# A change to a kernel

A Trainium2 kernel in Tile for eight cores. Each change is traced through the code before it is run; then its result is given, and at the end why.

## The inputs

From the reference program:

~~~python
kernel_name = 'mk_adj_resnorm_d2_adj_r2_e39ee8'
~~~

The reference program's inputs, by name, type and shape, before any split over the cores:

~~~text
x: bfloat16 [4096, 128]
adj: bfloat16 [4096, 4096]
L0_gnn_d_list: bfloat16 [3, 4096]
L0_gnn_weight: bfloat16 [128, 128]
L0_gnn_filt: bfloat16 [3, 4096]
L0_gnn_bias: bfloat16 [128]
L1_gnn_W_in: bfloat16 [128, 128]
L1_gnn_W_out: bfloat16 [128, 128]
~~~

## The kernel

This version passes the check below.

~~~python
from contextlib import ExitStack
import concourse.bass as bass
from concourse import mybir
from concourse.replica_groups import get_cc_xor_peer_info
from concourse.masks import make_identity
F32 = mybir.dt.float32
BF = mybir.dt.bfloat16
ACTF = mybir.ActivationFunctionType
ALU = mybir.AluOpType
AX = mybir.AxisListType
ET = mybir.EngineType
GROUPS = [list(range(8))]
EPS = 1e-5
def input_shard_spec():
    return {}
def kernel(tc, ins, outs):
    nc = tc.nc
    x, adj = ins["x"], ins["adj"]
    w0, wi, wo = ins["L0_gnn_weight"], ins["L1_gnn_W_in"], ins["L1_gnn_W_out"]
    dl, fl, bias = ins["L0_gnn_d_list"], ins["L0_gnn_filt"], ins["L0_gnn_bias"]
    out = outs[0]
    adj_own = adj.rearrange("(q c b a e) j -> c q b a e j", q=4, c=8, b=2, a=32, e=2)
    x_own = x.rearrange("(q c b a e) f -> c q a b (e f)", q=4, c=8, b=2, a=32, e=2)
    x_all = x.rearrange("(q w a e) f -> q a w (e f)", q=4, w=16, a=32, e=2)
    dl_own = dl.rearrange("r (q c s) -> c (r q) s", q=4, c=8)
    fl_own = fl.rearrange("r (q c s) -> c (r q) s", q=4, c=8)
    out_v = out.rearrange("(q c b a e) f -> b q a c (e f)", q=4, c=8, b=2, a=32, e=2)
    with (
        tc.sbuf_pool(name="sb", bufs=1) as sb,
        tc.sbuf_pool(name="tmp", bufs=3) as tmp,
        tc.psum_pool(name="ps", bufs=1) as ps,
    ):
        def bank(n, shape=(128, 512), dt=F32):
            return ps.tile(list(shape), dt, name=f"bank{n}", tag=f"bank{n}")
        L = [
            [sb.tile([128, 4, 1024 // n], BF, name=f"L{k}_{g}") for g in range(n)] for k, n in enumerate((2, 2, 2, 2))
        ]
        fill = sb.tile([128, 512], BF, name="fill")
        AT = sb.tile([128, 16, 16, 32], F32, name="AT")
        AN = [[sb.tile([128, 2, 2048], BF, name=f"AN{h}_{b}") for b in range(2)] for h in range(2)]
        X = sb.tile([128, 16, 258], BF, name="X")
        XO = sb.tile([128, 4, 128], BF, name="XO")
        Tm = [sb.tile([128, 128], BF, name=f"Tm{k}") for k in range(4)]
        Tall = [sb.tile([128, 8, 128], BF, name=f"Tall{k}") for k in range(4)]
        X1b = [sb.tile([128, 130], BF, name=f"X1b{k}") for k in range(4)]
        X1T = [sb.tile([128, 2, 128], BF, name=f"X1T{h}") for h in range(2)]
        Ym = [sb.tile([128, 2, 128], BF, name=f"Ym{h}") for h in range(2)]
        Yall = [sb.tile([128, 8, 2, 128], BF, name=f"Yall{h}") for h in range(2)]
        Qp = [sb.tile([128, 8, 128], BF, name=f"Qp{q}") for q in range(4)]
        Qall = [sb.tile([128, 8, 128], BF, name=f"Qall{q}") for q in range(4)]
        QT = sb.tile([128, 4, 4, 32], BF, name="QT")
        W0 = sb.tile([128, 128], BF, name="W0")
        WI = sb.tile([128, 128], BF, name="WI")
        WO = sb.tile([128, 128], BF, name="WO")
        wo_rows = sb.tile([128, 128], BF, name="wo_rows")
        wo_last = sb.tile([128, 128], BF, name="wo_last")
        BI = sb.tile([1, 128], BF, name="BI")
        ones1 = sb.tile([1, 128], BF, name="ones1")
        ones12 = sb.tile([12, 1], F32, name="ones12")
        ident = sb.tile([128, 128], BF, name="ident")
        D = sb.tile([12, 128], BF, name="D")
        FL = sb.tile([12, 128], BF, name="FL")
        V = sb.tile([12, 128], F32, name="V")
        V2 = sb.tile([12, 2, 2, 4, 32], F32, name="V2")
        M4 = sb.tile([12, 4], F32, name="M4")
        S = sb.tile([128, 4], F32, name="S")
        G = [sb.tile([128, 256], BF, name=f"G{h}") for h in range(2)]
        gx = sb.tile([128, 4, 128], F32, name="gx")
        kd = sb.tile([128, 4, 128], BF, name="kd")
        eps = sb.tile([128, 1], F32, name="eps")
        dmy = sb.tile([128, 1], F32, name="dmy")
        dg = sb.tile([128, 4, 2], F32, name="dg")
        rowdeg = sb.tile([128, 4], F32, name="rowdeg")
        epsd = sb.tile([128, 4], F32, name="epsd")
        ratio = sb.tile([128, 4], F32, name="ratio")
        Fm = [sb.tile([128, 2, 128], BF, name=f"Fm{b}") for b in range(2)]
        Fall = [sb.tile([128, 8, 2, 128], BF, name=f"Fall{b}") for b in range(2)]
        ATb = AT[:].rearrange("p w k c -> p w (k c)").bitcast(BF).rearrange("p w (i e) -> p w e i", e=2)
        def safe_deg(dst, deg):
            n = deg.shape[-1]
            z = tmp.tile([128, n], F32, name=f"z{n}")
            nc.vector.tensor_scalar(out=z[:], in0=deg, scalar1=0.0, scalar2=None, op0=ALU.is_le)
            nc.vector.scalar_tensor_tensor(out=dst, in0=deg, scalar=0.0, in1=z[:], op0=ALU.max, op1=ALU.add)
        def layernorm(srcs, dsts, eps_of, on_act, before_act=None):
            n = len(srcs)
            st = [tmp.tile([128, 6], F32, name=f"st{m}") for m in range(n)]
            mv = [tmp.tile([128, 2], F32, name=f"mv{m}") for m in range(n)]
            sd = [tmp.tile([128, 1], F32, name=f"sd{m}") for m in range(n)]
            rs = [tmp.tile([128, 1], F32, name=f"rs{m}") for m in range(n)]
            nm = tmp.tile([128, 1], F32, name="nm")
            for m in range(n):
                nc.vector.bn_stats(out=st[m][:], in_=srcs[m])
            for m in range(n):
                nc.vector.bn_aggr(out=mv[m][:], in_=st[m][:])
                nc.scalar.activation(out=sd[m][:], in_=mv[m][:, 1:2], func=ACTF.Sqrt, bias=eps_of[m])
            for m in range(n):
                nc.vector.reciprocal(out=rs[m][:], in_=sd[m][:])
                if m in on_act:
                    nc.vector.scalar_tensor_tensor(
                        out=nm[:], in0=mv[m][:, 0:1], scalar=-1.0, in1=rs[m][:], op0=ALU.mult, op1=ALU.mult
                    )
                    if before_act:
                        before_act()
                    nc.scalar.activation(
                        out=dsts[m], in_=srcs[m], func=ACTF.Identity, scale=rs[m][:], bias=nm[:]
                    )
                else:
                    nc.vector.tensor_scalar(
                        out=dsts[m],
                        in0=srcs[m],
                        scalar1=mv[m][:, 0:1],
                        scalar2=rs[m][:],
                        op0=ALU.subtract,
                        op1=ALU.mult,
                    )
        with ExitStack() as stack:
            stack.enter_context(
                tc.manual_schedule(engines={ET.PE, ET.DVE, ET.Activation, ET.SP, ET.Pool})
            )
            nc.vector.memset(X[:, :, 0:1], 1.0)
            nc.vector.memset(X[:, :, 257:258], 1.0)
            nc.vector.memset(eps[:], EPS)
            for q in range(4):
                nc.scalar.dma_start(out=X[32 * q : 32 * q + 32, :, 1:257], in_=x_all[q])
            nc.gpsimd.memset(fill[:], 0.0)
            for b in range(2):
                nc.vector.memset(Fall[b][:], 0.0)
            cc = stack.enter_context(
                tc.collective(
                    replica_groups=GROUPS,
                    shared_outs=[t[:] for t in (*Tall, *Yall, *Qall, *Fall)],
                    sems=14,
                )
            )
            sems = cc.sems
            n_sent = [0]
            def send(dst, src, **pattern):
                sem = sems[n_sent[0]]
                n_sent[0] += 1
                inc = cc.remote_dma_broadcast_einops(dst[:], src, remote_sem=sem, **pattern)
                cc.wait_inc(sem, inc, acquire=[dst[:]])
            def keep_warm(n, b):
                junk = bank(b)
                for _ in range(n):
                    nc.tensor.matmul(junk[:], lhsT=fill[:, 0:128], rhs=fill[:], start=True, stop=True)
            def to_rank0(arm, r):
                chip = arm.logical - arm.logical % 8
                return get_cc_xor_peer_info(chip + r, r, node_id_4=arm.node_id_4)
            def gather(pairs):
                mine = sems[n_sent[0] : n_sent[0] + len(pairs)]
                n_sent[0] += len(pairs)
                for arm in tc.SwitchCoreId([ET.Pool]):
                    me = arm.logical % 8
                    peer = to_rank0(arm, me)
                    for (dst, src), sem in zip(pairs, mine):
                        cc.remote_dma(
                            dst[:, me],
                            src[:],
                            remote_sem=sem,
                            pid=peer.peer_pid,
                            routing_id=peer.peer_routing_id,
                            dma_engine_mask=peer.peer_dma_mask,
                        )
                    if me == 0:
                        inc = sum(to_rank0(arm, r).peer_dma_mask.bit_count() for r in range(8))
                        for (dst, src), sem in zip(pairs, mine):
                            cc.wait_inc(sem, inc, acquire=[dst[:]])
            pid_s = nc.sync.partition_id()
            nc.sync.dma_start(out=D[:], in_=dl_own[bass.ds(pid_s, 1)].rearrange("o r s -> (o r) s"))
            nc.sync.dma_start(out=FL[:], in_=fl_own[bass.ds(pid_s, 1)].rearrange("o r s -> (o r) s"))
            def load_cols(k):
                n = 1024 // len(L[k])
                for g, tile in enumerate(L[k]):
                    for q in range(4):
                        j0 = 1024 * q + n * g
                        nc.sync.dma_start(
                            out=tile[32 * q : 32 * q + 32, :, :],
                            in_=adj_own[bass.ds(pid_s, 1), :, k // 2, :, k % 2, j0 : j0 + n].rearrange(
                                "o q a j -> a (o q) j"
                            ),
                        )
            load_cols(0)
            nc.scalar.activation(out=dmy[:], in_=eps[:], func=ACTF.Sqrt, bias=eps[:])
            for k in (1, 2, 3):
                load_cols(k)
            def load_rows(h, b, q):
                nc.sync.dma_start(
                    out=AN[h][b][32 * q : 32 * q + 32, :, :],
                    in_=adj_own[bass.ds(pid_s, 1), q, b, :, :, 2048 * h : 2048 * h + 2048].rearrange(
                        "o a e j -> (o a) e j"
                    ),
                )
            for q in range(4):
                load_rows(0, 0, q)
            make_identity(nc, ident[:])
            pid_g = nc.gpsimd.partition_id()
            nc.gpsimd.dma_start(out=BI[:], in_=bias[:].unsqueeze(0))
            nc.gpsimd.tensor_copy(
                out=XO[:].rearrange("p (b e) f -> p b (e f)", b=2), in_=X[:, bass.ds(2 * pid_g, 2), 1:257]
            )
            nc.vector.memset(ones1[:], 1.0)
            nc.vector.memset(ones12[:], 1.0)
            for k in range(4):
                nc.vector.memset(X1b[k][:, 0:1], 1.0)
            nc.vector.tensor_reduce(
                out=M4[:], in_=ident[0:12, 0:12].rearrange("p (r q) -> p q r", r=3), axis=AX.X, op=ALU.add
            )
            nc.vector.tensor_tensor(out=V[:], in0=D[:], in1=D[:], op=ALU.mult)
            nc.vector.tensor_tensor(out=V[:], in0=V[:], in1=FL[:], op=ALU.mult)
            for q in range(4):
                nc.vector.tensor_scalar(
                    out=V2[:, :, :, q, :],
                    in0=V[:].rearrange("p (b a e) -> p b e a", b=2, e=2),
                    scalar1=M4[:, q : q + 1],
                    scalar2=None,
                    op0=ALU.mult,
                )
            keep_warm(12, 4)
            sps = bank(2, (128, 4))
            for k in range(4):
                nc.tensor.matmul(
                    sps[:, k : k + 1],
                    lhsT=V2[:, k // 2, k % 2].rearrange("p q a -> p (q a)"),
                    rhs=ones12[:],
                    start=True,
                    stop=True,
                )
            nc.vector.tensor_copy(out=S[:], in_=sps[:])
            keep_warm(4, 4)
            ups = [None, None]
            n_mm = [0, 0]
            def pass2(k, lo, hi, cores=range(8)):
                h = lo // 256
                if ups[h] is None:
                    ups[h] = bank(2 + 2 * h, (128, 256))
                for c in cores:
                    nc.tensor.matmul(
                        ups[h][:, lo - 256 * h : hi - 256 * h],
                        lhsT=Tall[k][:, c, :],
                        rhs=ATb[:, 2 * c + k // 2, k % 2, lo:hi],
                        start=(n_mm[h] == 0),
                        stop=(k == 3 and c == 7),
                        skip_group_check=True,
                    )
                    n_mm[h] += 1
            def pass1(k, acc, w0, w1):
                for w in range(w0, w1):
                    for e in range(2):
                        nc.tensor.matmul(
                            acc[:, e : e + 129],
                            lhsT=ATb[:, w, e, 128 * k : 128 * k + 128],
                            rhs=X[:, w, 129 * e : 129 * e + 129],
                            skip_group_check=True,
                            start=(w == 0 and e == 0),
                            stop=(w == 15 and e == 1),
                        )
            def col_slice(k, j0):
                n = 1024 // len(L[k])
                return L[k][j0 // n][:, :, j0 % n : j0 % n + 256]
            acc = None
            zps = [bank(n, (128, 128)) for n in (3, 5, 6, 7)]
            for k in range(4):
                for wq in range(4):
                    nc.vector.transpose(
                        out=AT[:, 4 * wq : 4 * wq + 4, 4 * k : 4 * k + 4, :].rearrange("p w k c -> p k w c"),
                        in_=col_slice(k, 256 * wq)
                        .bitcast(F32)
                        .rearrange("p q (w a) -> p q w a", a=32),
                    )
                acc = bank(k % 2)
                if k == 0:
                    pass1(k, acc, 0, 4)
                    keep_warm(1, 4)
                    pass1(k, acc, 4, 8)
                    for m in range(4):
                        nc.tensor.matmul(zps[m][:], lhsT=ident[:], rhs=XO[:, m, :], start=True, stop=False)
                    pass1(k, acc, 8, 16)
                elif k == 1:
                    pass1(k, acc, 0, 16)
                elif k == 2:
                    pass2(0, 0, 128)
                    pass1(k, acc, 0, 8)
                    pass2(0, 128, 256)
                    pass1(k, acc, 8, 16)
                else:
                    pass2(0, 256, 384)
                    pass2(1, 0, 256)
                    pass1(k, acc, 0, 8)
                    pass2(1, 256, 384, range(2))
                    pass1(k, acc, 8, 12)
                    pass2(1, 256, 384, range(2, 4))
                    pass1(k, acc, 12, 16)
                if k == 0:
                    for m in range(4):
                        nc.tensor.matmul(zps[m][:], lhsT=ones1[:], rhs=BI[:], start=False, stop=False)
                nc.scalar.activation(out=Tm[k][:], in_=acc[:, 1:129], func=ACTF.Copy, scale=S[:, k : k + 1])
                send(Tall[k], Tm[k][:], repeat="R p f -> S p R f")
                if k == 2:
                    nc.gpsimd.dma_start(out=W0[:], in_=w0[:, :])
                nc.scalar.copy(out=dg[:, k, :], in_=acc[:, 0:258].rearrange("p (t s) -> p s t", s=129)[:, 0, :])
            nc.gpsimd.dma_start(out=WI[:], in_=wi[:, :])
            nc.gpsimd.dma_start(out=wo_rows[1:128, :], in_=wo[0:127, :])
            nc.gpsimd.dma_start(out=wo_rows[0:1, :], in_=wo[127:128, :])
            nc.gpsimd.dma_start(out=wo_last[:], in_=wo[127, :].partition_broadcast(128))
            nc.scalar.copy(out=AN[0][1][0:32, 0, 0:1], in_=Tm[3][0:32, 0:1])
            for q in range(4):
                load_rows(0, 1, q)
            for b in range(2):
                for q in range(4):
                    load_rows(1, b, q)
            pass2(1, 256, 384, range(4, 8))
            pass2(0, 384, 512)
            pass2(1, 384, 512, range(4))
            pass2(2, 0, 256)
            pass2(3, 0, 256)
            pass2(1, 384, 512, range(4, 8))
            def evac_update(h):
                nc.scalar.copy(out=G[h][:], in_=ups[h][:])
            def add_update(h):
                for m in range(2):
                    nc.tensor.matmul(
                        zps[2 * h + m][:], lhsT=G[h][:, 128 * m : 128 * m + 128], rhs=W0[:], start=False, stop=True
                    )
            def x1(h, before_act=None):
                layernorm(
                    [zps[2 * h + m][:] for m in range(2)], [X1b[2 * h + m][:, 1:129] for m in range(2)], [eps[:]] * 2, (1,), before_act
                )
            evac_update(0)
            pass2(2, 256, 384, range(3))
            add_update(0)
            pass2(2, 256, 384, range(3, 8))
            pass2(2, 384, 512)
            pass2(3, 256, 512)
            x1(0, lambda: evac_update(1))
            U = {}
            unit_bank = (0, 1, 2, 5, 4, 6, 0, 1)
            def p3out(us, ks):
                for k in ks:
                    for u in us:
                        if k == 0:
                            U[u] = bank(unit_bank[u])
                        nc.tensor.matmul(
                            U[u][:],
                            lhsT=X1b[k][:, 0:128],
                            rhs=AN[u // 4][k // 2][:, k % 2, 512 * (u % 4) : 512 * (u % 4) + 512].rearrange(
                                "p (c a e) -> p c e a", a=32, e=2
                            ),
                            start=(k == 0),
                            stop=(k == 3),
                        )
            def p3out_send(q):
                for m in range(2):
                    (nc.vector.tensor_copy if m and q < 3 else nc.scalar.copy)(
                        out=Qp[q][:, 4 * m : 4 * m + 4, :], in_=U[2 * q + m][:].rearrange("p (c j) -> p c j", c=4)
                    )
                send(Qall[q], Qp[q][:], rearrange="R p S f -> S p R f")
            def y_transpose(h):
                tp = bank(3 + 4 * h, (128, 2, 128), BF)
                for m in range(2):
                    nc.tensor.transpose(tp[:, m, :], X1b[2 * h + m][:, 1:129], ident[:])
                (nc.vector.tensor_copy if h else nc.scalar.copy)(out=X1T[h][:], in_=tp[:])
            def y_mul(h):
                yp = bank(3 + 4 * h, (128, 2, 128))
                for m in range(2):
                    nc.tensor.matmul(yp[:, m, :], lhsT=X1T[h][:, m, :], rhs=WI[:], start=True, stop=True)
                (nc.vector.tensor_copy if h else nc.scalar.copy)(out=Ym[h][:], in_=yp[:])
            def y_send(h):
                send(Yall[h], Ym[h][:], repeat="R p k f -> S p R k f")
            def qsum(q, k0=0, k1=4):
                with nc.allow_low_precision(reason="the sum is a bf16 matmul operand"):
                    nc.vector.tensor_reduce(
                        out=QT[:, k0:k1, q, :],
                        in_=Qall[q][:, :, 32 * k0 : 32 * k1].rearrange("p r (k a) -> p k a r", a=32),
                        axis=AX.X,
                        op=ALU.add,
                    )
            p3out((0, 1), (0,))
            add_update(1)
            x1(1)
            dgs = tmp.tile([128, 4], F32, name="dgs")
            nc.vector.tensor_reduce(out=dgs[:], in_=dg[:], axis=AX.X, op=ALU.add)
            safe_deg(rowdeg[:], dgs[:])
            nc.vector.scalar_tensor_tensor(
                out=epsd[:], in0=rowdeg[:], scalar=EPS, in1=rowdeg[:], op0=ALU.mult, op1=ALU.mult
            )
            p3out((2, 3), (0,))
            p3out((0, 1, 2, 3), (1,))
            y_transpose(0)
            p3out((0, 1, 2, 3), (2,))
            y_mul(0)
            y_transpose(1)
            p3out((0, 1), (3,))
            p3out_send(0)
            y_send(0)
            p3out((2, 3), (3,))
            p3out_send(1)
            y_mul(1)
            p3out((4, 5), (0,))
            y_send(1)
            p3out((6, 7), (0,))
            p3out((4, 5, 6, 7), (1,))
            qsum(0)
            nc.gpsimd.tensor_tensor(out=WO[:], in0=wo_rows[:], in1=wo_last[:], op=ALU.subtract)
            for u in range(4, 8):
                p3out((u,), (2, 3))
                if u % 2:
                    p3out_send(u // 2)
            for k in range(4):
                nc.scalar.activation(out=gx[:, k, :], in_=X1b[k][:, 1:129], func=ACTF.Copy, scale=rowdeg[:, k : k + 1])
            def part_out(k0):
                for k in (k0, k0 + 1):
                    if k not in cds:
                        cds[k] = bank(0, (128, 2)) if k == k0 else cds[k0]
                        ops[k] = bank((4, 1)[k0 // 2], (128, 2, 128)) if k == k0 else ops[k0]
                    nc.tensor.matmul(
                        cds[k][:, k - k0 : k - k0 + 1],
                        lhsT=QT[:, k].rearrange("f q a -> f (q a)"),
                        rhs=ident[:, 0:1],
                        start=True,
                        stop=True,
                    )
                for k in (k0, k0 + 1):
                    nc.tensor.matmul(
                        ops[k][:, k - k0, :],
                        lhsT=QT[:, k].rearrange("f q a -> f (q a)"),
                        rhs=WO[:],
                        start=True,
                        stop=True,
                    )
            cds, ops = {}, {}
            def degree_ratio(k0):
                cg = tmp.tile([128, 2], F32, name="cg")
                cr = tmp.tile([128, 2], F32, name="cr")
                safe_deg(cg[:], cds[k0][:])
                nc.vector.reciprocal(out=cr[:], in_=cg[:])
                nc.vector.tensor_tensor(
                    out=ratio[:, k0 : k0 + 2], in0=rowdeg[:, k0 : k0 + 2], in1=cr[:], op=ALU.mult
                )
            accs = [None] * 4
            n_in = [0] * 4
            def p3in(k, k2s):
                if accs[k] is None:
                    accs[k] = bank((2, 5, 3, 7)[k], (128, 128))
                for k2 in k2s:
                    for c in range(8):
                        nc.tensor.matmul(
                            accs[k][:],
                            lhsT=ATb[:, 2 * c + k2 // 2, k2 % 2, 128 * k : 128 * k + 128],
                            rhs=Yall[k2 // 2][:, c, k2 % 2, :],
                            start=(n_in[k] == 0),
                            stop=(n_in[k] == 32),
                        )
                        n_in[k] += 1
            def p3in_rest(k):
                nc.tensor.matmul(accs[k][:], lhsT=ident[:], rhs=kd[:, k, :], start=False, stop=(n_in[k] == 32))
                n_in[k] += 1
            def kd_sum(k):
                nc.vector.scalar_tensor_tensor(
                    out=kd[:, k, :],
                    in0=ops[k][:, k % 2, :],
                    scalar=ratio[:, k : k + 1],
                    in1=gx[:, k, :],
                    op0=ALU.mult,
                    op1=ALU.add,
                )
            ln = {}
            def ln_stats(k):
                st = tmp.tile([128, 6], F32, name="fst")
                mv = tmp.tile([128, 2], F32, name="fmv")
                sd = tmp.tile([128, 1], F32, name="fsd")
                ln[k] = st, mv, sd
                nc.vector.bn_stats(out=st[:], in_=accs[k][:])
            def ln_sd(k):
                st, mv, sd = ln[k]
                nc.vector.bn_aggr(out=mv[:], in_=st[:])
                nc.scalar.activation(out=sd[:], in_=mv[:, 1:2], func=ACTF.Sqrt, bias=epsd[:, k : k + 1])
            def ln_apply(k, on_act):
                st, mv, sd = ln[k]
                rs = tmp.tile([128, 1], F32, name="frs")
                nc.vector.reciprocal(out=rs[:], in_=sd[:])
                dst = Fm[k // 2][:, k % 2, :]
                if on_act:
                    nm = tmp.tile([128, 1], F32, name="fnm")
                    nc.vector.scalar_tensor_tensor(
                        out=nm[:], in0=mv[:, 0:1], scalar=-1.0, in1=rs[:], op0=ALU.mult, op1=ALU.mult
                    )
                    nc.scalar.activation(out=dst, in_=accs[k][:], func=ACTF.Identity, scale=rs[:], bias=nm[:])
                else:
                    nc.vector.tensor_scalar(
                        out=dst, in0=accs[k][:], scalar1=mv[:, 0:1], scalar2=rs[:], op0=ALU.subtract, op1=ALU.mult
                    )
            qsum(1)
            qsum(2, 0, 2)
            qsum(2, 2, 4)
            qsum(3, 0, 2)
            p3in(0, (0, 1))
            p3in(1, (0, 1))
            p3in(0, (2, 3))
            p3in(1, (2, 3))
            part_out(0)
            degree_ratio(0)
            kd_sum(0)
            kd_sum(1)
            qsum(3, 2, 4)
            p3in(2, (0, 1, 2))
            p3in_rest(0)
            p3in_rest(1)
            p3in(2, (3,))
            ln_stats(0)
            ln_stats(1)
            ln_sd(0)
            ln_sd(1)
            part_out(2)
            ln_apply(0, True)
            ln_apply(1, False)
            degree_ratio(2)
            kd_sum(2)
            kd_sum(3)
            p3in(3, (0, 1, 2))
            p3in_rest(2)
            p3in_rest(3)
            ln_stats(2)
            ln_sd(2)
            p3in(3, (3,))
            ln_apply(2, True)
            ln_stats(3)
            ln_sd(3)
            ln_apply(3, False)
            gather(list(zip(Fall, Fm)))
            for h in range(2):
                for q in range(4):
                    (nc.scalar if h and q % 2 else nc.sync).dma_start(
                        out=out_v[h, q], in_=Fall[h][32 * q : 32 * q + 32, :, :, :].rearrange("p c e f -> p c (e f)")
                    )
~~~

## The check

Each version is built for the chip and then run in the instruction-level simulator with its race detector on. The run must end, and the outputs must be finite and agree with the reference within bounds. A version can fail by a data race, a semaphore race, a deadlock, NaN or inf, wrong values, a read of memory that it has not written, or a refusal by the build. The simulator fills memory that was never written with NaN and refuses most reads of bytes that still belong to an earlier tile. Tile gives a tile its slot at its first write; tiles of one tag take their slots in the order in which the code first writes them, while other ready work may be reordered; a deadlock over slots is found when the kernel is built.

## Change 1, to the kernel above

~~~diff
--- before.py
+++ after.py
@@ -73,8 +73,11 @@
         rowdeg = sb.tile([128, 4], F32, name="rowdeg")
         epsd = sb.tile([128, 4], F32, name="epsd")
         ratio = sb.tile([128, 4], F32, name="ratio")
-        Fm = [sb.tile([128, 2, 128], BF, name=f"Fm{b}") for b in range(2)]
-        Fall = [sb.tile([128, 8, 2, 128], BF, name=f"Fall{b}") for b in range(2)]
+        FA = sb.tile([128, 2, 128], BF, name="FA")
+        FB = [sb.tile([128, 128], BF, name=f"FB{u}") for u in range(2)]
+        FA_all = sb.tile([128, 8, 2, 128], BF, name="FA_all")
+        FB_all = [sb.tile([64, 8, 2, 128], BF, name=f"FB_all{u}") for u in range(2)]
+        epsu = sb.tile([128, 2], F32, name="epsu")
         ATb = AT[:].rearrange("p w k c -> p w (k c)").bitcast(BF).rearrange("p w (i e) -> p w e i", e=2)
         def safe_deg(dst, deg):
             n = deg.shape[-1]
@@ -123,12 +126,12 @@
             for q in range(4):
                 nc.scalar.dma_start(out=X[32 * q : 32 * q + 32, :, 1:257], in_=x_all[q])
             nc.gpsimd.memset(fill[:], 0.0)
-            for b in range(2):
-                nc.vector.memset(Fall[b][:], 0.0)
+            for t in (FA_all, *FB_all):
+                nc.vector.memset(t[:], 0.0)
             cc = stack.enter_context(
                 tc.collective(
                     replica_groups=GROUPS,
-                    shared_outs=[t[:] for t in (*Tall, *Yall, *Qall, *Fall)],
+                    shared_outs=[t[:] for t in (*Tall, *Yall, *Qall, FA_all, *FB_all)],
                     sems=14,
                 )
             )
@@ -146,25 +149,26 @@
             def to_rank0(arm, r):
                 chip = arm.logical - arm.logical % 8
                 return get_cc_xor_peer_info(chip + r, r, node_id_4=arm.node_id_4)
-            def gather(pairs):
-                mine = sems[n_sent[0] : n_sent[0] + len(pairs)]
-                n_sent[0] += len(pairs)
+            def gather(parts):
+                mine = sems[n_sent[0] : n_sent[0] + len(parts)]
+                n_sent[0] += len(parts)
                 for arm in tc.SwitchCoreId([ET.Pool]):
                     me = arm.logical % 8
                     peer = to_rank0(arm, me)
-                    for (dst, src), sem in zip(pairs, mine):
-                        cc.remote_dma(
-                            dst[:, me],
-                            src[:],
-                            remote_sem=sem,
-                            pid=peer.peer_pid,
-                            routing_id=peer.peer_routing_id,
-                            dma_engine_mask=peer.peer_dma_mask,
-                        )
+                    for (dst, moves), sem in zip(parts, mine):
+                        for to, src in moves(me):
+                            cc.remote_dma(
+                                to,
+                                src,
+                                remote_sem=sem,
+                                pid=peer.peer_pid,
+                                routing_id=peer.peer_routing_id,
+                                dma_engine_mask=peer.peer_dma_mask,
+                            )
                     if me == 0:
                         inc = sum(to_rank0(arm, r).peer_dma_mask.bit_count() for r in range(8))
-                        for (dst, src), sem in zip(pairs, mine):
-                            cc.wait_inc(sem, inc, acquire=[dst[:]])
+                        for (dst, moves), sem in zip(parts, mine):
+                            cc.wait_inc(sem, inc * len(moves(0)), acquire=[dst[:]])
             pid_s = nc.sync.partition_id()
             nc.sync.dma_start(out=D[:], in_=dl_own[bass.ds(pid_s, 1)].rearrange("o r s -> (o r) s"))
             nc.sync.dma_start(out=FL[:], in_=fl_own[bass.ds(pid_s, 1)].rearrange("o r s -> (o r) s"))
@@ -383,6 +387,11 @@
             nc.vector.scalar_tensor_tensor(
                 out=epsd[:], in0=rowdeg[:], scalar=EPS, in1=rowdeg[:], op0=ALU.mult, op1=ALU.mult
             )
+            for u in range(2):
+                for e in range(2):
+                    nc.sync.dma_start(
+                        out=epsu[64 * e : 64 * e + 64, u : u + 1], in_=epsd[64 * u : 64 * u + 64, 2 + e : 3 + e]
+                    )
             p3out((2, 3), (0,))
             p3out((0, 1, 2, 3), (1,))
             y_transpose(0)
@@ -410,7 +419,7 @@
             def part_out(k0):
                 for k in (k0, k0 + 1):
                     if k not in cds:
-                        cds[k] = bank(0, (128, 2)) if k == k0 else cds[k0]
+                        cds[k] = bank((0, 6)[k0 // 2], (128, 2)) if k == k0 else cds[k0]
                         ops[k] = bank((4, 1)[k0 // 2], (128, 2, 128)) if k == k0 else ops[k0]
                     nc.tensor.matmul(
                         cds[k][:, k - k0 : k - k0 + 1],
@@ -428,16 +437,32 @@
                         stop=True,
                     )
             cds, ops = {}, {}
-            def degree_ratio(k0):
-                cg = tmp.tile([128, 2], F32, name="cg")
-                cr = tmp.tile([128, 2], F32, name="cr")
-                safe_deg(cg[:], cds[k0][:])
-                nc.vector.reciprocal(out=cr[:], in_=cg[:])
-                nc.vector.tensor_tensor(
-                    out=ratio[:, k0 : k0 + 2], in0=rowdeg[:, k0 : k0 + 2], in1=cr[:], op=ALU.mult
-                )
+            def degree_ratio():
+                deg = [cds[k0][:] for k0 in (0, 2)]
+                z, g, r = ([tmp.tile([128, 2], F32, name=f"c{v}{m}") for m in range(2)] for v in "zgr")
+                for step in range(4):
+                    for m in range(2):
+                        if step == 0:
+                            nc.vector.tensor_scalar(out=z[m][:], in0=deg[m], scalar1=0.0, scalar2=None, op0=ALU.is_le)
+                        elif step == 1:
+                            nc.vector.scalar_tensor_tensor(
+                                out=g[m][:], in0=deg[m], scalar=0.0, in1=z[m][:], op0=ALU.max, op1=ALU.add
+                            )
+                        elif step == 2:
+                            nc.vector.reciprocal(out=r[m][:], in_=g[m][:])
+                        else:
+                            nc.vector.tensor_tensor(
+                                out=ratio[:, 2 * m : 2 * m + 2],
+                                in0=rowdeg[:, 2 * m : 2 * m + 2],
+                                in1=r[m][:],
+                                op=ALU.mult,
+                            )
             accs = [None] * 4
             n_in = [0] * 4
+            def own_rows(k, w, e):
+                if k < 2:
+                    return ATb[:, w, e, 128 * k : 128 * k + 128]
+                return ATb[:, w, e, 256:512].rearrange("p (b m) -> p b m", b=2)[:, :, 64 * (k - 2) : 64 * (k - 2) + 64]
             def p3in(k, k2s):
                 if accs[k] is None:
                     accs[k] = bank((2, 5, 3, 7)[k], (128, 128))
@@ -445,14 +470,28 @@
                     for c in range(8):
                         nc.tensor.matmul(
                             accs[k][:],
-                            lhsT=ATb[:, 2 * c + k2 // 2, k2 % 2, 128 * k : 128 * k + 128],
+                            lhsT=own_rows(k, 2 * c + k2 // 2, k2 % 2),
                             rhs=Yall[k2 // 2][:, c, k2 % 2, :],
                             start=(n_in[k] == 0),
                             stop=(n_in[k] == 32),
+                            skip_group_check=True,
                         )
                         n_in[k] += 1
             def p3in_rest(k):
-                nc.tensor.matmul(accs[k][:], lhsT=ident[:], rhs=kd[:, k, :], start=False, stop=(n_in[k] == 32))
+                if k < 2:
+                    nc.tensor.matmul(
+                        accs[k][:], lhsT=ident[:], rhs=kd[:, k, :], start=False, stop=(n_in[k] == 32), skip_group_check=True
+                    )
+                else:
+                    for e in range(2):
+                        nc.tensor.matmul(
+                            accs[k][64 * e : 64 * e + 64, :],
+                            lhsT=ident[:, 64 * (k - 2) : 64 * (k - 2) + 64],
+                            rhs=kd[:, 2 + e, :],
+                            start=False,
+                            stop=(n_in[k] == 32),
+                            skip_group_check=True,
+                        )
                 n_in[k] += 1
             def kd_sum(k):
                 nc.vector.scalar_tensor_tensor(
@@ -473,12 +512,12 @@
             def ln_sd(k):
                 st, mv, sd = ln[k]
                 nc.vector.bn_aggr(out=mv[:], in_=st[:])
-                nc.scalar.activation(out=sd[:], in_=mv[:, 1:2], func=ACTF.Sqrt, bias=epsd[:, k : k + 1])
+                nc.scalar.activation(out=sd[:], in_=mv[:, 1:2], func=ACTF.Sqrt, bias=(epsd[:, k : k + 1] if k < 2 else epsu[:, k - 2 : k - 1]))
             def ln_apply(k, on_act):
                 st, mv, sd = ln[k]
                 rs = tmp.tile([128, 1], F32, name="frs")
                 nc.vector.reciprocal(out=rs[:], in_=sd[:])
-                dst = Fm[k // 2][:, k % 2, :]
+                dst = FA[:, k, :] if k < 2 else FB[k - 2][:]
                 if on_act:
                     nm = tmp.tile([128, 1], F32, name="fnm")
                     nc.vector.scalar_tensor_tensor(
@@ -490,45 +529,49 @@
                         out=dst, in0=accs[k][:], scalar1=mv[:, 0:1], scalar2=rs[:], op0=ALU.subtract, op1=ALU.mult
                     )
             qsum(1)
-            qsum(2, 0, 2)
-            qsum(2, 2, 4)
+            qsum(2)
             qsum(3, 0, 2)
+            qsum(3, 2, 4)
             p3in(0, (0, 1))
             p3in(1, (0, 1))
             p3in(0, (2, 3))
             p3in(1, (2, 3))
             part_out(0)
-            degree_ratio(0)
+            p3in(2, (0,))
+            part_out(2)
+            degree_ratio()
+            p3in(2, (1, 2))
             kd_sum(0)
             kd_sum(1)
-            qsum(3, 2, 4)
-            p3in(2, (0, 1, 2))
             p3in_rest(0)
             p3in_rest(1)
+            kd_sum(2)
             p3in(2, (3,))
             ln_stats(0)
             ln_stats(1)
             ln_sd(0)
             ln_sd(1)
-            part_out(2)
+            kd_sum(3)
+            p3in(3, (0,))
+            p3in_rest(2)
+            p3in_rest(3)
+            p3in(3, (1, 2, 3))
             ln_apply(0, True)
             ln_apply(1, False)
-            degree_ratio(2)
-            kd_sum(2)
-            kd_sum(3)
-            p3in(3, (0, 1, 2))
-            p3in_rest(2)
-            p3in_rest(3)
             ln_stats(2)
             ln_sd(2)
-            p3in(3, (3,))
             ln_apply(2, True)
             ln_stats(3)
             ln_sd(3)
             ln_apply(3, False)
-            gather(list(zip(Fall, Fm)))
-            for h in range(2):
-                for q in range(4):
-                    (nc.scalar if h and q % 2 else nc.sync).dma_start(
-                        out=out_v[h, q], in_=Fall[h][32 * q : 32 * q + 32, :, :, :].rearrange("p c e f -> p c (e f)")
-                    )
+            def unit_moves(u):
+                return lambda me: [(FB_all[u][:, me, e, :], FB[u][64 * e : 64 * e + 64, :]) for e in range(2)]
+            gather(
+                [(FA_all, lambda me: [(FA_all[:, me], FA[:])])] + [(FB_all[u], unit_moves(u)) for u in range(2)]
+            )
+            for h, q, src in [(0, q, FA_all[32 * q : 32 * q + 32]) for q in range(4)] + [
+                (1, q, FB_all[q // 2][32 * (q % 2) : 32 * (q % 2) + 32]) for q in range(4)
+            ]:
+                (nc.scalar if h and q % 2 else nc.sync).dma_start(
+                    out=out_v[h, q], in_=src.rearrange("p c e f -> p c (e f)")
+                )
~~~

### Trace

1. Hunks in order.
 - `Fm`/`Fall` become `FA`, `FB[u]`, `FA_all`, `FB_all[u]` (64 partitions) and `epsu`.
 - The memsets and `shared_outs` follow the new names.
 - `gather` takes a list of moves per destination and multiplies the waited increment.
 - Four SP DMAs fill `epsu` from `epsd`.
 - `cds[2]` moves from bank 0 to bank 6.
 - `degree_ratio` treats both halves in lockstep, with tags `cz0` to `cr1`.
 - `own_rows` gives `p3in` a split stationary operand for k of 2 and 3; `p3in_rest` writes 64-partition halves for them.
 - `ln_sd` and `ln_apply` read `epsu` and write `FB`.
 - The tail is reordered, and the output DMAs read `FA_all`/`FB_all`.

2. Semaphore count. `send` runs four times for `Tall`, twice for `Yall`, four times for `Qall`: 10. `gather` now takes `len(parts)` = 3, so indices 10 to 12 of `sems=14`. The slice `mine` has all three.

3. Waited value. For FA each of eight senders makes one `remote_dma`, giving `inc`. For FB, `unit_moves(u)` returns two moves, and the wait is `inc * len(moves(0))` = 2·inc. Could a partial set of arrivals meet it? The sum over all senders and both moves equals exactly 2·inc if each transfer increments by its mask's bit count, the same rule the old line used. No subset reaches it, so the acquire of `dst[:]` comes after all bytes land.

4. Move shapes. `FB_all[u][:, me, e, :]` is [64,128] and `FB[u][64 * e : 64 * e + 64, :]` is [64,128]. For e=1 the source starts at partition 64 and the destination at 0; dim 0 on each side steps one partition. The lambda in `unit_moves` binds `u` through the function argument, so no late binding arises.

5. Row meaning for k≥2. `own_rows(2, w, e)` selects columns 256+128b+m, b in 0..1, m in 0..63, so output partition 64b+m carries old block 2+b, row m. For k=3, m runs 64..127. The stationary access pattern is [128, 2, 64], steps 256 and 2 elements of bf16 within the partition, since `ATb` interleaves e. The product 2·64 = 128 equals the output's partitions. Is a stationary operand with two free dims legal? An operand carries several step/count pairs, and no line demands one for the weights. `rhs` in `p3out` already has three free dims against a flat output. Fast weight load describes chunks of 32 columns; 64 is a whole number of such chunks, but the skill does not say how two dims are encoded there. This is a leftover risk, not a shown fault.

6. `p3in_rest(2)`: e=0 writes `accs[2][0:64]` with `ident[:, 0:64]` and `kd[:, 2, :]`, so partition m gets row m of block 2. e=1 writes partitions 64..127 from `kd[:, 3, :]`. For k=3, `ident[:, 64:128]` picks rows 64..127. Both agree with step 5. Output start 64 is an allowed column position and M=64 is two quadrants.

7. Accumulation flags. Unit 2: `p3in` counts 0..7, then 8..23, then 24..31; rest comes at 32 with `stop` on both halves. Unit 3: 0..7, rest at 8 with stop False, then 9..32, the last one stopping. `start` is true only at count 0, covering all four quadrants of the bank. After that all 128 columns' bits are set, so each half adds. Does the second half after a stop lose anything? The skill's PSUM page states `last_mm` acts as no flag, and `skip_group_check=True` is set on all of these.

8. `epsu`. Partition 64e+m, column u, receives `epsd[64u+m, 2+e]`, matching step 5. All four (u, e) pairs cover 128×2, so no unwritten byte remains. `epsd` is written by the preceding `scalar_tensor_tensor`. On SP these DMAs sit after every `load_rows` and before the output DMAs, so the wait for DVE holds back nothing that DVE needs. `ln_sd(2)` takes `epsu[:, 0:1]` as a [128,1] bias; Tile orders it after the DMAs.

9. Banks. Bank 6 held `zps[3]`, then U[5], which `p3out_send(2)` evacuates in the u=5 trip. `cds[2]` is first written in `part_out(2)`, later in code. Bank 0: U[6], then `cds[0]`. Bank 1: U[7], then `ops[2]`. Bank 3: `yp` of half 0, then `accs[2]`, first written after `part_out(0)`. Bank 7 likewise for `accs[3]`. Every earlier tile's last reader is already traced, and none depends on a later writer, so no slot cycle appears.

10. `degree_ratio()` order. DVE runs z0, z1, g0, g1, r0, r1, ratio. Inputs `cds[0]`, `cds[2]` have both columns written by `part_out`. Is PE able to reach `part_out(2)` before DVE blocks? It needs `QT[:, 2:4]` for all q; `qsum(3, 2, 4)` now precedes `degree_ratio` on DVE. PE needs no DVE result other than the qsums up to there. The generator unpack evaluates each `v` in turn, so six distinct tags result. Each instruction has one PSUM tensor at most.

11. Tail order. `kd_sum(0..1)` precede `p3in_rest(0..1)`; `kd_sum(2)` and `kd_sum(3)` both precede `p3in_rest(2)`, which reads both. `ln_stats(0)` follows rest(0). `ln_stats(2)` follows rest(2), and `ln_stats(3)` follows the final `p3in(3, (1, 2, 3))`. Tag `fst` has three slots: the fourth tile, `ln_stats(3)`, needs `ln_sd(0)`'s read, traced earlier. `fsd` and `frs` release similarly with `ln_apply(0)`.

12. Outputs. For h=1, q=3 the source is `FB_all[1][32:64]`, rows m=96..127, which is q=3 under (q a). `e` in slot 2 of the tile matches `(e f)`. For h=0, `FA[:, k, :]` has e=k. Cores other than 0 read bytes that the memsets over `(FA_all, *FB_all)` wrote.

13. Space. The growth is one 4 KiB gather tile plus small tags; the large tiles come to well under 208 KiB.

14. Weighing. No data race, uncounted increment or wrong row mapping was found. The riskiest access is the split stationary operand of `own_rows` with its half-partition `p3in_rest`; the matching 64e+m mapping in `epsu`, `ident` slices and `unit_moves` closes its value side, while a builder refusal of the two-dim weights stays a small possibility. The forecast is a pass.

Verdict before the run: it passes the check (chance of passing: 80 in 100).

### Result

The version was refused by the build.

~~~text
AssertionError: matmul: the stationary operand (lhsT) lowers to [[16384, 128], [256, 2], [2, 64]], which must be a [K, M] pattern with exactly one free dimension (got 3 dims including the partition dim); slice or rearrange lhsT so its free dims merge (the compiler back end: "RHS AP can only have one free dimension")
~~~

## Trying a fix

The message describes one stationary operand: [16384, 128] is the partition dim of `ATb` (16·16·32 fp32 words are 16384 bf16 elements). [256, 2] is `b`, 128 columns of interleave step 2, and [2, 64] is `m`. Since 64·2 is not 256, the two free dims cannot merge. They come from the added `own_rows`, for k of 2 or 3. Step 5 left this as a small risk and argued from the moving operand of `p3out`, which the rule does not cover. A repair must supply weights with one free dim and still put block 2+b on partitions 64b+m. Two matmuls of 64 columns do that locally; reordering `AT` would disturb `pass1` and `pass2`. The other printed `lhsT` patterns, `QT`, `V2` and the `ident` slices included, merge to one free dim.

~~~diff
--- before.py
+++ after.py
@@ -462,6 +462,7 @@
             def own_rows(k, w, e):
                 if k < 2:
-                    return ATb[:, w, e, 128 * k : 128 * k + 128]
-                return ATb[:, w, e, 256:512].rearrange("p (b m) -> p b m", b=2)[:, :, 64 * (k - 2) : 64 * (k - 2) + 64]
+                    return [(0, 128, ATb[:, w, e, 128 * k : 128 * k + 128])]
+                j0 = 256 + 64 * (k - 2)
+                return [(64 * b, 64 * b + 64, ATb[:, w, e, j0 + 128 * b : j0 + 128 * b + 64]) for b in range(2)]
             def p3in(k, k2s):
                 if accs[k] is None:
@@ -469,12 +470,13 @@
                 for k2 in k2s:
                     for c in range(8):
-                        nc.tensor.matmul(
-                            accs[k][:],
-                            lhsT=own_rows(k, 2 * c + k2 // 2, k2 % 2),
-                            rhs=Yall[k2 // 2][:, c, k2 % 2, :],
-                            start=(n_in[k] == 0),
-                            stop=(n_in[k] == 32),
-                            skip_group_check=True,
-                        )
+                        for lo, hi, rows in own_rows(k, 2 * c + k2 // 2, k2 % 2):
+                            nc.tensor.matmul(
+                                accs[k][lo:hi, :],
+                                lhsT=rows,
+                                rhs=Yall[k2 // 2][:, c, k2 % 2, :],
+                                start=(n_in[k] == 0),
+                                stop=(n_in[k] == 32),
+                                skip_group_check=True,
+                            )
                         n_in[k] += 1
             def p3in_rest(k):
~~~

Each stationary operand is now 64 or 128 columns at step 2, one free dim. Both halves start at count 0; each clears only its own two quadrants, so the second start leaves the first half's bits set. Both stop at count 32, and `n_in` still advances once per pair. No tile or semaphore is added. The remaining risks lie in code the refusal hid: the `epsu` DMAs and the two-move gather with different start partitions. A pass is likely. Chance of passing: 83 in 100.

The patched version passed the check.

The run confirms that the two-dim stationary operand was the fault and that the `epsu` DMAs and the two-move gather behind it pass; the patched version was not run on a chip. The patch cures the fault and keeps every mapping of the change. It gives up the single full-width matmul: `p3in` for k of 2 and 3 now issues 128 matmuls in place of 64. No other printed `lhsT` needs mending.

## Why change 1 failed

The build's rule decides: a stationary operand is `[K, M]` with one free dimension, whatever the moving operand may carry. Before the change the slice `128 * k : 128 * k + 128` gave one run of 128 columns for every k, so nothing had to merge.

On a chip. The build refuses this version, so no program exists and nothing reaches a chip.

The trace in hindsight. Step 5 met the exact place, called it "a leftover risk, not a shown fault" because "no line demands one for the weights", and step 14 then weighed a refusal as only "a small possibility". A rule that was not found was taken as near to permission. "64 is a whole number of such chunks" does not help either: the Trainium skill's TensorE page derives the step between weight chunks as `-(32*step)`, from one column step, and here the step from column 63 to 64 is 130 elements, not 2. The half-partition writes of `p3in_rest`, which step 14 named beside it as risky, are the form that the patched version uses for `p3in` as well.

Smaller slips: step 9 puts `zps[3]` in bank 6, but `(3, 5, 6, 7)` gives `zps[2]`; bank 7 holds `zps[3]`. Step 10 says PE needs only the qsums from DVE, yet `p3out_send(2)` evacuates `U[5]` from bank 6 with `nc.vector.tensor_copy`; it is traced earlier, so the conclusion stands.

To carry over. When a change slices or regroups a matmul's `lhsT`, write its steps and counts and check that all free dims merge into one; a multi-dim `rhs` elsewhere is no evidence for the stationary side.
